# Two pre-norm graph layers: graph attention, then batch-normalised graph convolution

A Trainium2 kernel in Tile, and a series of changes to it. Each change is traced through the code, then its result is given.

`layers(False)` walks 16 graphs: `attention` emits scores, exponentials and value products in steps, while generators woven by `background` prepare later graphs and run the second layer's aggregation and `hidden` for the previous one. Inside `tc.manual_schedule` PE issues in the order in which the code writes its instructions; the other engines may be reordered, and Tile orders every tile's readers, writers and slots. In `layers` PSUM is split into four banks for scores, one for `o` and `sums`, one for `ot` and two of tag "mm" that all other matmuls and transposes share. The exponentials are taken without a row maximum, and the softmax sums' reciprocals are kept in `seen`. `second` applies the batch norms from `stats1` and `stats2`, and `flag` checks the range of `seen` so that a pass with a maximum repeats the work if a sum left it.

## The reference

~~~python
import numpy as np
import jax
import jax.numpy as jnp
def _softmax(x, axis=-1):
    return jax.nn.softmax(x, axis=axis)
def _gelu(x):
    return jax.nn.gelu(x, approximate=True)
def _silu(x):
    return jax.nn.silu(x)
def _sigmoid(x):
    return jax.nn.sigmoid(x)
def _layernorm(x, axis=-1, eps=1e-5):
    m = jnp.mean(x, axis=axis, keepdims=True)
    v = jnp.var(x, axis=axis, keepdims=True)
    return (x - m) / jnp.sqrt(v + eps)
def _scatter_add(tgt, idx, src, axis=0):
    return tgt.at[idx].add(src)
def _segment_sum(src, seg, n):
    return jax.ops.segment_sum(src, seg, n)
kernel_name = 'mk_adj_preln_d2_adj_256_8bd7a6'
def setup_inputs(seed: int = 0):
    np.random.seed(seed)
    _w = jnp.asarray
    def _rec_inputs():
        import jax
        import jax.numpy as jnp
        _gk = jax.random.key(seed)
        x = -0.0002928 + 1 * jax.random.normal(jax.random.fold_in(_gk, 1), (16, 1024, 256), jnp.float32)
        _a = jax.random.bernoulli(jax.random.fold_in(_gk, 2), 0.00390625, (1024, 1024))
        _a = jnp.logical_or(_a, jnp.swapaxes(_a, -1, -2))
        _a = jnp.logical_or(_a, jnp.eye(1024, dtype=bool))
        _af = _a.astype(jnp.float32)
        _af = _af * jax.random.uniform(jax.random.fold_in(_gk, 3), (1024, 1024), jnp.float32, 0.05, 5.06092)
        adj = _af
        return x, adj
    x, adj = _rec_inputs()
    def _L0_gnn_setup():
        import jax, jax.numpy as jnp
        import numpy as np
        HEADS = 4
        key = jax.random.key(seed)
        k1, k2, k3 = jax.random.split(key, 3)
        B, N, C = (16, 1024, 256)
        x = jax.random.normal(k1, (B, N, C), dtype=jnp.float32)
        para = jnp.ones((1, C, 32, 32), dtype=jnp.float32)
        adj = jax.random.normal(k2, (N, N), dtype=jnp.float32)
        kv_w = jax.random.normal(k3, (C, 2 * C), dtype=jnp.float32) * 0.02
        return {'x': x, 'para': para, 'adj': adj, 'kv_w': kv_w}
    _L0_gnn_all = _L0_gnn_setup()
    _L0_gnn_in = {k: v for k, v in _L0_gnn_all.items() if k in ('para', 'kv_w', )}
    del _L0_gnn_all
    def _L1_gnn_setup():
        import jax, jax.numpy as jnp
        import numpy as np
        EPS = 1e-05
        def _batchnorm(x, gamma, beta):
            mu = jnp.mean(x, axis=0)
            var = jnp.var(x, axis=0)
            return (x - mu) * jax.lax.rsqrt(var + EPS) * gamma + beta
        key = jax.random.key(seed)
        ks = jax.random.split(key, 4)
        b, n, d, h, o = (32, 2048, 256, 512, 256)
        features = jax.random.normal(ks[0], (b, n, d), dtype=jnp.float32)
        A = jax.random.uniform(ks[1], (n, n), dtype=jnp.float32)
        lim1 = float(np.sqrt(6.0 / (d + h)))
        W1 = jax.random.uniform(ks[2], (h, d), minval=-lim1, maxval=lim1, dtype=jnp.float32)
        b1 = jnp.zeros((h,), jnp.float32)
        lim2 = float(np.sqrt(6.0 / (h + o)))
        W2 = jax.random.uniform(ks[3], (o, h), minval=-lim2, maxval=lim2, dtype=jnp.float32)
        b2 = jnp.zeros((o,), jnp.float32)
        g1 = jnp.ones((h,), jnp.float32)
        be1 = jnp.zeros((h,), jnp.float32)
        g2 = jnp.ones((o,), jnp.float32)
        be2 = jnp.zeros((o,), jnp.float32)
        return {'features': features, 'A': A, 'W1': W1, 'b1': b1, 'g1': g1, 'be1': be1, 'W2': W2, 'b2': b2, 'g2': g2, 'be2': be2}
    _L1_gnn_all = _L1_gnn_setup()
    _L1_gnn_in = {k: v for k, v in _L1_gnn_all.items() if k in ('W1', 'b1', 'g1', 'be1', 'W2', 'b2', 'g2', 'be2', )}
    del _L1_gnn_all
    return {
        "x": x,
        "adj": adj,
        "L0_gnn_para": _L0_gnn_in["para"],
        "L0_gnn_kv_w": _L0_gnn_in["kv_w"],
        "L1_gnn_W1": _L1_gnn_in["W1"],
        "L1_gnn_b1": _L1_gnn_in["b1"],
        "L1_gnn_g1": _L1_gnn_in["g1"],
        "L1_gnn_be1": _L1_gnn_in["be1"],
        "L1_gnn_W2": _L1_gnn_in["W2"],
        "L1_gnn_b2": _L1_gnn_in["b2"],
        "L1_gnn_g2": _L1_gnn_in["g2"],
        "L1_gnn_be2": _L1_gnn_in["be2"],
    }
def reference(x, adj, L0_gnn_para, L0_gnn_kv_w, L1_gnn_W1, L1_gnn_b1, L1_gnn_g1, L1_gnn_be1, L1_gnn_W2, L1_gnn_b2, L1_gnn_g2, L1_gnn_be2):
    import jax
    import jax.numpy as jnp
    def _L0_gnn_ref(x, para, adj, kv_w):
        import jax, jax.numpy as jnp
        import numpy as np
        HEADS = 4
        B, N, C = x.shape
        h = HEADS
        hd = C // h
        fea = jnp.transpose(x, (0, 2, 1))
        c_adj = jnp.mean(fea, axis=1)
        diff = c_adj[:, None, :] - c_adj[:, :, None]
        A = jnp.abs(jnp.abs(jax.nn.sigmoid(diff) - 0.5) - 0.5) * 2.0
        A_s = (A + jnp.transpose(A, (0, 2, 1))) * 0.5
        Wg = adj[None, :, :] * A_s
        g = jnp.einsum('bcn,bnm->bcm', fea, Wg)
        g = jax.nn.relu(g * para.reshape(1, C, N))
        q = jnp.transpose(g, (0, 2, 1)).reshape(B, N, h, hd).transpose(0, 2, 1, 3)
        kv = (x @ kv_w).reshape(B, N, 2, h, hd).transpose(2, 0, 3, 1, 4)
        k, v = (kv[0], kv[1])
        scale = (1.0 + 1e-06) / (np.sqrt(hd) + 1e-06)
        attn = jax.nn.softmax(jnp.einsum('bhnd,bhmd->bhnm', q, k) * scale, axis=-1)
        out = jnp.einsum('bhnm,bhmd->bhnd', attn, v)
        return out.transpose(0, 2, 1, 3).reshape(B, N, C)
    def _L1_gnn_ref(features, A, W1, b1, g1, be1, W2, b2, g2, be2):
        import jax, jax.numpy as jnp
        import numpy as np
        EPS = 1e-05
        def _batchnorm(x, gamma, beta):
            mu = jnp.mean(x, axis=0)
            var = jnp.var(x, axis=0)
            return (x - mu) * jax.lax.rsqrt(var + EPS) * gamma + beta
        b, n, d = features.shape
        A_norm = A + jnp.eye(n, dtype=A.dtype)
        deg = jnp.sum(A_norm, axis=0) + jnp.sum(A_norm, axis=1) - jnp.diagonal(A_norm)
        dinv = jax.lax.rsqrt(deg)
        A_hat = A_norm * dinv[:, None] * dinv[None, :]
        agg = jnp.einsum('nm,bmd->bnd', A_hat, features)
        x = agg.reshape(-1, d)
        h = jax.nn.relu(_batchnorm(x @ W1.T + b1, g1, be1))
        out = h @ W2.T + b2
        out = _batchnorm(out, g2, be2)
        return out.reshape(b, n, -1)
    h = jnp.maximum(_layernorm(x, axis=-1), 0.0)
    x = x + _L0_gnn_ref(h, L0_gnn_para, adj, L0_gnn_kv_w)
    h = jnp.maximum(_layernorm(x, axis=-1), 0.0)
    x = x + _L1_gnn_ref(h, adj, L1_gnn_W1, L1_gnn_b1, L1_gnn_g1, L1_gnn_be1, L1_gnn_W2, L1_gnn_b2, L1_gnn_g2, L1_gnn_be2)
    return x
~~~

## The kernel

This version passes the check below.

~~~python
import math
from contextlib import ExitStack
import concourse.bass as bass
import concourse.tile as tile
from concourse import mybir
from concourse._compat import with_exitstack
from concourse.masks import make_identity
F32 = mybir.dt.float32
AF = mybir.ActivationFunctionType
ALU = mybir.AluOpType
AX = mybir.AxisListType
PSUM = bass.MemoryType.PSUM
DRAM = bass.MemoryType.DRAM
P = 128
HEADS = 4
EPS = 1e-5
@with_exitstack
def gnn_two_layers_kernel(
    ctx: ExitStack,
    tc: tile.TileContext,
    x: bass.AP,
    adj: bass.AP,
    adj_t: bass.AP,
    para: bass.AP,
    kv_w: bass.AP,
    w1_t: bass.AP,
    w2_t: bass.AP,
    vecs: bass.AP,
    out: bass.AP,
):
    nc = tc.nc
    B, N, C = x.shape
    H1 = w1_t.shape[1]
    NT = N // P
    CC = C // P
    HC = H1 // P
    HD = C // HEADS
    FB = 512
    NH = N // FB
    TH = 2
    NP = NT // TH
    HW = P // 2
    NG = NT // 2
    SCALE = (1.0 + 1e-06) / (math.sqrt(HD) + 1e-06)
    const = ctx.enter_context(tc.tile_pool(name="const", bufs=1))
    dram = ctx.enter_context(tc.tile_pool(name="dram", bufs=1, space=DRAM))
    ident = const.tile([P, P], F32, name="ident")
    make_identity(nc, ident)
    neg_half = const.tile([P, NT], F32, name="neg_half")
    nc.gpsimd.memset(neg_half, -0.5)
    vec = const.tile([P, 18], F32, name="vec")
    nc.sync.dma_start(out=vec, in_=vecs)
    b1, g1, be1 = (vec[:, i * HC : (i + 1) * HC] for i in range(3))
    b2, g2, be2 = (vec[:, 3 * HC + i * CC : 3 * HC + (i + 1) * CC] for i in range(3))
    stats1 = const.tile([P, HC, B * NH, 6], F32, name="stats1")
    stats2 = const.tile([P, CC, B * NH, 6], F32, name="stats2")
    x1_d = [dram.tile([P, NT, C], F32, name=f"x1_d{b}") for b in range(B)]
    aht_d = dram.tile([NH, NP, P, TH, FB], F32, name="aht_d")
    y1_d = [dram.tile([P, HC, FB], F32, name=f"y1_d{i}") for i in range(B * NH)]
    UNITS = B * CC * NH
    seen = const.tile([P, UNITS, FB // P, 2], F32, name="seen")
    ones = const.tile([P, 1], F32, name="ones")
    nc.gpsimd.memset(ones, 1.0)
    def rsqrt(dst, src, add, tmp):
        nc.gpsimd.tensor_scalar_add(tmp, src, add)
        nc.gpsimd.tensor_tensor(dst, tmp, neg_half[:, : dst.shape[1]], op=ALU.pow)
    def layers(shifted):
        kind = "s" if shifted else "f"
        st = ExitStack()
        big = st.enter_context(tc.tile_pool(name=f"big_{kind}", bufs=1))
        p1 = st.enter_context(tc.tile_pool(name=f"p1_{kind}", bufs=1))
        p2 = st.enter_context(tc.tile_pool(name=f"p2_{kind}", bufs=2))
        p3 = st.enter_context(tc.tile_pool(name=f"p3_{kind}", bufs=3))
        p4 = st.enter_context(tc.tile_pool(name=f"p4_{kind}", bufs=4))
        p5 = st.enter_context(tc.tile_pool(name=f"p5_{kind}", bufs=5))
        ps_sc = st.enter_context(tc.tile_pool(name=f"ps_sc_{kind}", bufs=2, space=PSUM))
        ps_o = st.enter_context(tc.tile_pool(name=f"ps_o_{kind}", bufs=1, space=PSUM))
        ps_t = st.enter_context(tc.tile_pool(name=f"ps_t_{kind}", bufs=1, space=PSUM))
        ps_mm = st.enter_context(tc.tile_pool(name=f"ps_mm_{kind}", bufs=2, space=PSUM))
        xs, hs, hts, ats, qs, ks, vs = {}, {}, {}, {}, {}, {}, {}
        csums, cbcs, weighted = {}, {}, {}
        complete = set()
        def bank(name):
            return ps_mm.tile([P, FB], F32, tag="mm", name=name)
        def product(dst, left, right, start, stop):
            for e in range(2):
                r = slice(e * HW, (e + 1) * HW)
                nc.tensor.matmul(dst[r], left[:, r], right, start=start, stop=stop)
        def load_x(b):
            xs[b] = p3.tile([P, NT, C], F32, tag="x", name=f"x_{b}")
            for half in range(2):
                t = slice(half * NT // 2, (half + 1) * NT // 2)
                nc.sync.dma_start(
                    out=xs[b][:, t], in_=x[b].rearrange("(t p) c -> p t c", p=P)[:, t]
                )
        def load_adj(q, th, name):
            t = p4.tile([P, TH, FB], F32, tag="adj", name=name)
            nc.sync.dma_start(
                out=t,
                in_=adj[th * TH * P : (th + 1) * TH * P, q * FB : (q + 1) * FB].rearrange(
                    "(t p) m -> p t m", p=P
                ),
            )
            return t
        load_x(0)
        kvw = big.tile([P, CC, 2 * C], F32, name="kvw")
        nc.sync.dma_start(out=kvw, in_=kv_w.rearrange("(k p) j -> p k j", p=P))
        para_sb = big.tile([P, CC, N], F32, name="para_sb")
        nc.sync.dma_start(out=para_sb, in_=para.rearrange("(k p) n -> p k n", p=P))
        w1 = big.tile([P, CC, H1], F32, name="w1")
        rows = big.tile([P, NH, NT], F32, name="rows")
        def broadcast_row(dst, col, name):
            for g in range(NT // 4):
                cb = p2.tile([P, 4, P], F32, tag="cb", name=f"cb_{name}_{g}")
                nc.vector.tensor_copy(
                    cb, col[:, 4 * g : 4 * g + 4].unsqueeze(2).to_broadcast([P, 4, P])
                )
                pt = bank(f"cbp_{name}_{g}")
                for j in range(4):
                    nc.tensor.transpose(pt[:, j * P : (j + 1) * P], cb[:, j, :], ident)
                nc.scalar.copy(dst[:, g * FB : (g + 1) * FB], pt)
                yield 0.5
        def load_adj_t(t, name):
            tile_ = p4.tile([P, N], F32, tag="adj", name=f"{name}_{t}")
            nc.sync.dma_start(out=tile_, in_=adj_t[t * P : (t + 1) * P, :])
            return tile_
        deg_sm = big.tile([P, 6, NT], F32, name="deg")
        row, diag, col, deg, tmp_deg, dinv = (deg_sm[:, i, :] for i in range(6))
        def degrees():
            nc.sync.dma_start(out=w1, in_=w1_t.rearrange("(k p) j -> p k j", p=P))
            nc.vector.tensor_reduce(row, rows.rearrange("p q t -> p t q"), AX.X, ALU.add)
            for t in range(NT):
                a = load_adj_t(t, "at1")
                db = p2.tile([P, P], F32, tag="cb", name=f"db_{t}")
                nc.vector.tensor_mul(db, a[:, t * P : (t + 1) * P], ident)
                nc.vector.tensor_reduce(diag[:, t : t + 1], db, AX.X, ALU.add)
                nc.vector.tensor_reduce(col[:, t : t + 1], a, AX.X, ALU.add)
                yield 0.0
            nc.vector.tensor_add(deg, col, row)
            nc.vector.tensor_sub(deg, deg, diag)
            rsqrt(dinv, deg, 1.0, tmp_deg)
            yield 0.0
        def graph():
            dbc = p1.tile([P, N], F32, tag="cbc", name="dbc")
            yield from broadcast_row(dbc, dinv, "deg")
            for t in range(NT):
                a = load_adj_t(t, "at2")
                blk = a[:, t * P : (t + 1) * P]
                nc.vector.tensor_add(blk, blk, ident)
                nc.vector.scalar_tensor_tensor(
                    a, a, dinv[:, t : t + 1], dbc, op0=ALU.mult, op1=ALU.mult
                )
                for g in range(NH):
                    nc.gpsimd.dma_start(
                        out=aht_d[g, t // TH, :, t % TH, :], in_=a[:, g * FB : (g + 1) * FB]
                    )
                yield 0.0
        def norm_relu(b, first):
            tag = "a" if first else "b"
            src = xs[b]
            st6 = p2.tile([P, NT, 6], F32, tag="st6", name=f"st6_{tag}_{b}")
            mv = p2.tile([P, NT, 2], F32, tag="mv", name=f"mv_{tag}_{b}")
            sm = p2.tile([P, 3, NT], F32, tag="lnsm", name=f"lnsm_{tag}_{b}")
            if first:
                csums[b] = p2.tile([P, NT], F32, tag="csum", name=f"csum_{b}")
            h = p2.tile([P, NT, C], F32, tag="h", name=f"h_{tag}_{b}")
            hs[tag, b] = h
            for half in range(2):
                ts = range(half * NT // 2, (half + 1) * NT // 2)
                sl = slice(ts[0], ts[-1] + 1)
                rstd, shift, tmp = (sm[:, i, sl] for i in range(3))
                for t in ts:
                    nc.vector.bn_stats(st6[:, t, :], src[:, t, :])
                    nc.vector.bn_aggr(mv[:, t, :], st6[:, t, :])
                rsqrt(rstd, mv[:, sl, 1], EPS, tmp)
                nc.vector.scalar_tensor_tensor(
                    shift, mv[:, sl, 0], -1.0, rstd, op0=ALU.mult, op1=ALU.mult
                )
                for t in ts:
                    nc.scalar.activation(
                        h[:, t, :],
                        src[:, t, :],
                        AF.Relu,
                        bias=sm[:, 1, t : t + 1],
                        scale=sm[:, 0, t : t + 1],
                        accum_out=csums[b][:, t : t + 1] if first else None,
                    )
                yield 0.0
        def transposed(b):
            h = hs["a", b]
            hts[b] = []
            for k in range(CC):
                ht = p3.tile([P, N], F32, tag="ht", name=f"ht_{b}_{k}")
                hts[b].append(ht)
                for g in range(NH):
                    pt = bank(f"htp_{b}_{k}_{g}")
                    for j in range(FB // P):
                        t = g * (FB // P) + j
                        nc.tensor.transpose(
                            pt[:, j * P : (j + 1) * P], h[:, t, k * P : (k + 1) * P], ident
                        )
                    copy = nc.scalar.copy if g else nc.vector.tensor_copy
                    copy(ht[:, g * FB : (g + 1) * FB], pt)
                    yield 0.5
        def weights(b, upto):
            csum, cbc = csums[b], cbcs[b]
            made = weighted.setdefault(b, [])
            while len(made) <= min(upto, NH * NP - 1):
                q, th = divmod(len(made), NP)
                a = load_adj(q, th, f"adj_{b}_{q}_{th}")
                w = p3.tile([P, TH, FB], F32, tag="w", name=f"w_{b}_{q}_{th}")
                if b == 0:
                    nc.vector.tensor_reduce(
                        rows[:, q, th * TH : (th + 1) * TH], a, AX.X, ALU.add
                    )
                for t in range(TH):
                    nc.scalar.activation(
                        w[:, t, :],
                        cbc[:, q * FB : (q + 1) * FB],
                        AF.Abs,
                        bias=csum[:, th * TH + t : th * TH + t + 1],
                        scale=-1.0,
                    )
                nc.scalar.activation(w, w, AF.Tanh, scale=-0.5 / C)
                nc.vector.scalar_tensor_tensor(w, w, 1.0, a, op0=ALU.add, op1=ALU.mult)
                made.append(w)
        def differences(b):
            cbcs[b] = p1.tile([P, N], F32, tag="cbc", name=f"cbc_{b}")
            yield from broadcast_row(cbcs[b], csums[b], f"c{b}")
            weights(b, 2)
        def queries(b):
            h = hs["a", b]
            qs[b] = [p4.tile([P, N], F32, tag="q", name=f"q_{b}_{k}") for k in range(CC)]
            for q in range(NH):
                cols = slice(q * FB, (q + 1) * FB)
                pgs = [bank(f"pg_{b}_{q}_{k}") for k in range(CC)]
                for th in range(NP):
                    i = q * NP + th
                    weights(b, i + 2)
                    for k in range(CC):
                        for j in range(TH):
                            t = th * TH + j
                            product(
                                pgs[k],
                                h[:, t, k * P : (k + 1) * P],
                                weighted[b][i][:, j, :],
                                t == 0,
                                t == NT - 1,
                            )
                        if th == NP - 1:
                            dst = qs[b][k][:, cols]
                            nc.vector.tensor_mul(dst, pgs[k], para_sb[:, k, cols])
                            nc.scalar.activation(dst, dst, AF.Relu, scale=SCALE)
                        yield 1.71
        def keys_values(b):
            ht = hts[b]
            ks[b] = [p4.tile([P, N], F32, tag="k", name=f"k_{b}_{k}") for k in range(CC)]
            for j in range(CC):
                for g in range(NH):
                    cols = slice(g * FB, (g + 1) * FB)
                    pk = bank(f"pk_{b}_{j}_{g}")
                    for k in range(CC):
                        product(
                            pk, kvw[:, k, j * P : (j + 1) * P], ht[k][:, cols], k == 0, k == CC - 1
                        )
                    nc.scalar.copy(ks[b][j][:, cols], pk)
                    yield 1.71
            vs[b] = [p4.tile([P, NT, P], F32, tag="v", name=f"v_{b}_{k}") for k in range(CC)]
            for g in range(NT // 2):
                pv = bank(f"pv_{b}_{g}").rearrange("p (j c) -> p j c", j=2)
                for j in range(2):
                    t = 2 * g + j
                    for k in range(CC):
                        product(
                            pv[:, j, :],
                            ht[k][:, t * P : (t + 1) * P],
                            kvw[:, k, C : 2 * C],
                            k == 0,
                            k == CC - 1,
                        )
                for k in range(CC):
                    nc.vector.tensor_copy(
                        vs[b][k][:, 2 * g : 2 * g + 2, :], pv[:, :, k * P : (k + 1) * P]
                    )
                yield 1.71
        def aggregate(b):
            h = hs["b", b]
            pieces = []
            def load(upto):
                while len(pieces) <= min(upto, NH * NP - 1):
                    g, th = divmod(len(pieces), NP)
                    a = p4.tile([P, TH, FB], F32, tag="adj", name=f"aht_{b}_{g}_{th}")
                    nc.sync.dma_start(out=a, in_=aht_d[g, th])
                    pieces.append(a)
            ats[b] = []
            for g in range(NH):
                at = p3.tile([P, CC, FB], F32, tag="ht", name=f"at_{b}_{g}")
                ats[b].append(at)
                pas = [bank(f"pa_{b}_{g}_{k}") for k in range(CC)]
                for th in range(NP):
                    i = g * NP + th
                    load(i + 2)
                    for k in range(CC):
                        for j in range(TH):
                            t = th * TH + j
                            product(
                                pas[k],
                                h[:, t, k * P : (k + 1) * P],
                                pieces[i][:, j, :],
                                t == 0,
                                t == NT - 1,
                            )
                        if th == NP - 1:
                            nc.vector.tensor_copy(at[:, k, :], pas[k])
                        yield 1.71
        def hidden(b):
            at = ats[b]
            parts = [(g, j) for g in range(NH) for j in range(HC)]
            if b == B - 1:
                parts.sort(key=lambda part: part[1])
            for g, j in parts:
                i = b * NH + g
                py = bank(f"py_{i}_{j}")
                for k in range(CC):
                    product(
                        py, w1[:, k, j * P : (j + 1) * P], at[g][:, k, :], k == 0, k == CC - 1
                    )
                y = p2.tile([P, FB], F32, tag="y", name=f"y_{i}_{j}")
                nc.scalar.activation(y, py, AF.Identity, bias=b1[:, j : j + 1])
                nc.vector.bn_stats(stats1[:, j, i, :], y)
                nc.gpsimd.dma_start(out=y1_d[i][:, j, :], in_=y)
                yield 1.71
        def normed(b):
            halves = norm_relu(b, False)
            for half in range(2):
                while (b, half) not in complete:
                    yield 0.1
                yield from halves if half else [next(halves)]
            nc.gpsimd.dma_start(out=x1_d[b], in_=xs[b])
        def load_and_norm(b):
            load_x(b)
            yield 0.0
            yield from norm_relu(b, True)
        def weave(main, *sides):
            side = (piece for part in sides for piece in part)
            for cost in main:
                yield cost + next(side, 0.0)
            yield from side
        def background(b):
            nothing = iter(())
            more = b + 1 < B
            if b == 0:
                yield from weave(queries(1), degrees())
                yield from weave(keys_values(1), graph())
                yield from load_and_norm(2)
            else:
                if more:
                    yield from weave(queries(b + 1), normed(b - 1))
                    yield from keys_values(b + 1)
                else:
                    yield from normed(b - 1)
                yield from weave(
                    aggregate(b - 1), load_and_norm(b + 2) if b + 2 < B else nothing
                )
            products = hidden(b - 1) if b > 0 else nothing
            for _ in range(HC):
                if b > 0:
                    yield next(products)
            if b + 2 < B:
                yield from differences(b + 2)
                yield from transposed(b + 2)
            yield from products
        def run(*parts):
            for part in parts:
                for _ in part:
                    pass
        def shifted_attention(b):
            for hd in range(HEADS):
                k, e = divmod(hd, 2)
                r = slice(e * HD, (e + 1) * HD)
                for t in range(NT):
                    name = f"{b}_{hd}_{t}"
                    sc = ps_sc.tile([P, N], F32, tag="sc", name=f"sc_{name}")
                    for g in range(NH):
                        nc.tensor.matmul(
                            sc[:, g * FB : (g + 1) * FB],
                            qs[b][k][r, t * P : (t + 1) * P],
                            ks[b][k][r, g * FB : (g + 1) * FB],
                            start=True,
                            stop=True,
                        )
                    sm = p2.tile([P, 3], F32, tag="smx", name=f"smx_{name}")
                    nc.vector.tensor_reduce(sm[:, 0:1], sc, AX.X, ALU.max, negate=True)
                    pr = p5.tile([P, N], F32, tag="p", name=f"p_{name}")
                    nc.scalar.activation(
                        pr, sc, AF.Exp, bias=sm[:, 0:1], accum_out=sm[:, 1:2]
                    )
                    nc.vector.reciprocal(sm[:, 2:3], sm[:, 1:2])
                    pt = p5.tile([P, N], F32, tag="p", name=f"pt_{name}")
                    for g in range(NH):
                        tp = bank(f"tp_{name}_{g}")
                        for j in range(FB // P):
                            m = g * (FB // P) + j
                            nc.tensor.transpose(
                                tp[:, j * P : (j + 1) * P], pr[:, m * P : (m + 1) * P], ident
                            )
                        nc.scalar.copy(pt[:, g * FB : (g + 1) * FB], tp)
                    po = bank(f"po_{name}")
                    for m in range(NT):
                        nc.tensor.matmul(
                            po[:, :HD],
                            pt[:, m * P : (m + 1) * P],
                            vs[b][k][:, m, r],
                            start=(m == 0),
                            stop=(m == NT - 1),
                        )
                    dst = xs[b][:, t, hd * HD : (hd + 1) * HD]
                    nc.vector.scalar_tensor_tensor(
                        dst, po[:, :HD], sm[:, 2:3], dst, op0=ALU.mult, op1=ALU.add
                    )
        def scores(b, k, f, g):
            made = []
            for m in (2 * g, 2 * g + 1):
                sc = ps_sc.tile([P, 2, FB], F32, tag="sc", name=f"sc_{b}_{k}_{f}_{m}")
                for e in range(2):
                    r = slice(e * HD, (e + 1) * HD)
                    nc.tensor.matmul(
                        sc[:, e, :],
                        ks[b][k][r, m * P : (m + 1) * P],
                        qs[b][k][r, f * FB : (f + 1) * FB],
                        start=True,
                        stop=True,
                    )
                pr = p5.tile([P, 2, FB], F32, tag="p", name=f"p_{b}_{k}_{f}_{m}")
                nc.scalar.activation(pr, sc, AF.Exp)
                made.append(pr)
            return made
        class Unit:
            def __init__(self, b, k, f):
                self.at = (b, k, f)
                self.name = f"{b}_{k}_{f}"
                self.acc = None
            def add(self, pr):
                if self.acc is None:
                    self.acc = p2.tile([P, 2, FB], F32, tag="acc", name=f"acc_{self.name}")
                    self.held = pr
                elif self.held is not None:
                    nc.vector.tensor_add(self.acc, self.held, pr)
                    self.held = None
                else:
                    nc.vector.tensor_add(self.acc, self.acc, pr)
            def values(self, g, prs):
                b, k, f = self.at
                if g == 0:
                    self.o = ps_o.tile([P, FB], F32, tag="o", name=f"o_{self.name}")
                for i, pr in enumerate(prs):
                    m = 2 * g + i
                    for e in range(2):
                        r = slice(e * HD, (e + 1) * HD)
                        nc.tensor.matmul(
                            self.o[r, :],
                            vs[b][k][:, m, r],
                            pr[:, e, :],
                            start=(m == 0),
                            stop=(m == NT - 1),
                        )
                if g == NG - 1:
                    self.os = p2.tile([P, FB], F32, tag="os", name=f"os_{self.name}")
                    nc.scalar.copy(self.os, self.o)
            def finish(self):
                b, k, f = self.at
                J = FB // P
                sums = ps_o.tile([P, J, 2], F32, tag="o", name=f"sums_{self.name}")
                for j in range(J):
                    for e in range(2):
                        nc.tensor.matmul(
                            sums[:, j, e : e + 1],
                            self.acc[:, e, j * P : (j + 1) * P],
                            ones,
                            start=True,
                            stop=True,
                        )
                inv = seen[:, (b * CC + k) * NH + f]
                nc.vector.reciprocal(inv, sums)
                pt = ps_t.tile([P, FB], F32, tag="ot", name=f"ot_{self.name}")
                for j in range(J):
                    nc.tensor.transpose(
                        pt[:, j * P : (j + 1) * P], self.os[:, j * P : (j + 1) * P], ident
                    )
                nc.vector.tensor_mul(
                    self.os.rearrange("p (j e c) -> p j e c", e=2, c=HD),
                    pt.rearrange("p (j e c) -> p j e c", e=2, c=HD),
                    inv.unsqueeze(3).to_broadcast([P, J, 2, HD]),
                )
                dst = xs[b][:, f * J : (f + 1) * J, k * P : (k + 1) * P]
                nc.vector.tensor_add(dst, self.os.rearrange("p (j c) -> p j c", c=P), dst)
                if k == CC - 1:
                    complete.add((b, f))
        def attention():
            units = [Unit(b, k, f) for b in range(B) for k in range(CC) for f in range(NH)]
            steps = [(u, g) for u in units for g in range(NG)]
            per_graph = CC * NH * NG
            before = ended = None
            bg, done, total = iter(()), 0.0, 0.0
            for s in range(len(steps) + 2):
                adds = []
                if s < len(steps):
                    unit, g = steps[s]
                    b = unit.at[0]
                    if s % per_graph == 0:
                        run(bg)
                        bg, done = background(b), 0.0
                        total = 41.0 * (b + 1 < B) + 41.0 * (b > 0) + 3.0 * (b + 2 < B)
                        total -= 12.0 * (b == B - 1)
                    made = scores(*unit.at, g)
                    adds = list(made)
                    due = total * (s % per_graph + 1) / per_graph
                else:
                    due += 3.0
                if ended is not None:
                    ended.finish()
                    if (B - 1, ended.at[2]) in complete:
                        yield
                ended = None
                if before is not None:
                    (last, g_last), prs = before
                    last.values(g_last, prs)
                    if g_last == NG - 1:
                        ended = last
                while done < due:
                    cost = next(bg, None)
                    if adds:
                        unit.add(adds.pop(0))
                    if cost is None:
                        break
                    done += cost
                for pr in adds:
                    unit.add(pr)
                before = (steps[s], made) if s < len(steps) else None
            run(bg)
        with st:
            if shifted:
                for b in range(B):
                    if b == 0:
                        run(norm_relu(0, True))
                    else:
                        run(load_and_norm(b))
                    run(differences(b), transposed(b), queries(b))
                    if b == 0:
                        run(degrees(), graph())
                    run(keys_values(b))
                    shifted_attention(b)
                    complete.update((b, half) for half in range(2))
                    run(normed(b), aggregate(b), hidden(b))
            else:
                with tc.manual_schedule(engines={mybir.EngineType.PE}):
                    run(norm_relu(0, True), differences(0), transposed(0), keys_values(0))
                    run(weave(queries(0), load_and_norm(1)), differences(1), transposed(1))
                    end = normed(B - 1)
                    for _ in attention():
                        next(end)
                    run(end, aggregate(B - 1), hidden(B - 1))
    def second(kind, midway=None):
        st = ExitStack()
        wp = st.enter_context(tc.tile_pool(name=f"wp_{kind}", bufs=1))
        yp = st.enter_context(tc.tile_pool(name=f"yp_{kind}", bufs=1))
        xp = st.enter_context(tc.tile_pool(name=f"xp_{kind}", bufs=5))
        io = st.enter_context(tc.tile_pool(name=f"io_{kind}", bufs=3))
        ps = st.enter_context(tc.tile_pool(name=f"ps_{kind}", bufs=4, space=PSUM))
        def affine(stats, gamma, beta, n, name):
            mv = wp.tile([P, n, 2], F32, name=f"mv_{name}")
            sm = wp.tile([P, 4, n], F32, name=f"sm_{name}")
            for j in range(n):
                nc.vector.bn_aggr(mv[:, j, :], stats[:, j].rearrange("p a s -> p (a s)"))
            s, sh, rstd, tmp = (sm[:, i, :] for i in range(4))
            rsqrt(rstd, mv[:, :, 1], EPS, tmp)
            nc.vector.tensor_mul(s, rstd, gamma)
            nc.vector.tensor_mul(sh, mv[:, :, 0], s)
            nc.vector.tensor_sub(sh, beta, sh)
            return s, sh
        xos = []
        def load_x1():
            b = len(xos)
            pool, tag = (xp, "xo") if b % 8 < 5 else (io, "yin")
            xo = pool.tile([P, NT, C], F32, tag=tag, name=f"xo_{kind}_{b}")
            nc.sync.dma_start(out=xo, in_=x1_d[b])
            xos.append(xo)
        with st:
            w2 = wp.tile([P, HC, C], F32, name="w2")
            nc.sync.dma_start(out=w2, in_=w2_t.rearrange("(k p) c -> p k c", p=P))
            s1, sh1 = affine(stats1, g1, be1, HC, "1")
            y2 = [yp.tile([P, CC, N], F32, name=f"y2_{kind}_{b}") for b in range(B)]
            for i in range(B * NH):
                b, g = divmod(i, NH)
                y = io.tile([P, HC, FB], F32, tag="yin", name=f"yin_{kind}_{i}")
                nc.sync.dma_start(out=y, in_=y1_d[i])
                for j in range(HC):
                    nc.scalar.activation(
                        y[:, j, :],
                        y[:, j, :],
                        AF.Relu,
                        bias=sh1[:, j : j + 1],
                        scale=s1[:, j : j + 1],
                    )
                for k in range(CC):
                    pz = ps.tile([P, FB], F32, tag="pz", name=f"pz_{kind}_{i}_{k}")
                    for j in range(HC):
                        nc.tensor.matmul(
                            pz,
                            w2[:, j, k * P : (k + 1) * P],
                            y[:, j, :],
                            start=(j == 0),
                            stop=(j == HC - 1),
                        )
                    dst = y2[b][:, k, g * FB : (g + 1) * FB]
                    nc.vector.tensor_scalar_add(dst, pz, b2[:, k : k + 1])
                    nc.vector.bn_stats(stats2[:, k, i, :], dst)
                if i % 4 == 3 and len(xos) < 5:
                    load_x1()
                if i == B * NH // 2 and midway is not None:
                    midway(ps.tile([P, FB], F32, tag="pz", name=f"good_{kind}")[:, 0:1])
            s2, sh2 = affine(stats2, g2, be2, CC, "2")
            for b in range(B):
                while len(xos) < min(b + 8, B):
                    load_x1()
                xo = xos[b]
                for k in range(CC):
                    nc.scalar.activation(
                        y2[b][:, k, :],
                        y2[b][:, k, :],
                        AF.Identity,
                        bias=sh2[:, k : k + 1],
                        scale=s2[:, k : k + 1],
                    )
                for g in range(NT // 2):
                    pt = ps.tile([P, 2, C], F32, tag="pz", name=f"pt_{kind}_{b}_{g}")
                    for j in range(2):
                        t = 2 * g + j
                        for k in range(CC):
                            nc.tensor.transpose(
                                pt[:, j, k * P : (k + 1) * P],
                                y2[b][:, k, t * P : (t + 1) * P],
                                ident,
                            )
                    dst = xo[:, 2 * g : 2 * g + 2, :]
                    nc.vector.tensor_add(dst, pt, dst)
                nc.gpsimd.dma_start(out=out[b].rearrange("(t p) c -> p t c", p=P), in_=xo)
    fp = ctx.enter_context(tc.tile_pool(name="fp", bufs=1))
    bad = fp.tile([1, 1], mybir.dt.int32, name="bad")
    def flag(good):
        ext = fp.tile([P, 4], F32, name="ext")
        flat = seen.rearrange("p u j e -> p (u j e)")
        nc.vector.tensor_reduce(ext[:, 0:1], flat, AX.X, ALU.max)
        nc.vector.tensor_reduce(ext[:, 1:2], flat, AX.X, ALU.min)
        nc.vector.tensor_scalar(ext[:, 0:1], ext[:, 0:1], 1e25, None, op0=ALU.is_le)
        nc.vector.tensor_scalar(ext[:, 1:2], ext[:, 1:2], 1e-30, None, op0=ALU.is_ge)
        nc.vector.tensor_mul(ext[:, 2:3], ext[:, 0:1], ext[:, 1:2])
        nc.tensor.matmul(good[0:1, :], ext[:, 2:3], ones, start=True, stop=True)
        nc.vector.tensor_scalar(bad, good[0:1, :], -1.0, float(P), op0=ALU.mult, op1=ALU.add)
    layers(False)
    second("f", flag)
    again = nc.values_load(bad[0:1, 0:1], min_val=0, max_val=P)
    with tc.If(again > 0):
        layers(True)
        second("s")
def kernel(**inputs):
    import numpy as _np
    import concourse.bacc as _bacc
    from concourse.bass_utils import run_bass_kernel_spmd as _run
    a = {k: _np.asarray(v) for k, v in inputs.items()}
    B, N, C = a["x"].shape
    def columns(v):
        return v.reshape(-1, P).T
    arrays = {
        "x": a["x"],
        "adj": a["adj"],
        "adj_t": a["adj"].T,
        "para": a["L0_gnn_para"].reshape(C, N),
        "kv_w": a["L0_gnn_kv_w"],
        "w1_t": a["L1_gnn_W1"].T,
        "w2_t": a["L1_gnn_W2"].T,
        "vecs": _np.concatenate(
            [columns(a["L1_gnn_" + n]) for n in ("b1", "g1", "be1", "b2", "g2", "be2")], axis=1
        ),
    }
    arrays = {f"in_{k}_dram": _np.ascontiguousarray(v) for k, v in arrays.items()}
    nc = _bacc.Bacc("TRN2", target_bir_lowering=False, num_devices=1)
    args = [
        nc.dram_tensor(k, v.shape, mybir.dt.from_np(v.dtype), kind="ExternalInput").ap()
        for k, v in arrays.items()
    ]
    args.append(nc.dram_tensor("out_0_dram", (B, N, C), F32, kind="ExternalOutput").ap())
    with tile.TileContext(nc) as tc:
        gnn_two_layers_kernel(tc, *args)
    r = _run(nc, [arrays], core_ids=[0])
    return r.results[0]["out_0_dram"]
~~~

## The check

Each version is built for the chip and then run in the instruction-level simulator with its race detector on. The run must end, and the outputs must be finite and agree with the reference within bounds. A version can fail by a data race (a PSUM bank conflict among them), a semaphore race, a deadlock, NaN or inf, wrong values, a read of memory that it has not written, or a refusal by the build. The simulator fills memory that was never written with NaN and refuses most reads of bytes that still belong to an earlier tile. Tile gives a tile its slot at its first write; tiles of one tag take their slots in the order in which the code first writes them, while other ready work may be reordered; a deadlock over slots is found when the kernel is built.

## Change 1, to the kernel above

~~~diff
--- before.py
+++ after.py
@@ -317,7 +317,7 @@
             at = ats[b]
             parts = [(g, j) for g in range(NH) for j in range(HC)]
             if b == B - 1:
-                parts.sort(key=lambda part: part[1])
+                parts.sort(key=lambda part: part[1] + 1.5 * part[0])
             for g, j in parts:
                 i = b * NH + g
                 py = bank(f"py_{i}_{j}")
@@ -325,7 +325,7 @@
                     product(
                         py, w1[:, k, j * P : (j + 1) * P], at[g][:, k, :], k == 0, k == CC - 1
                     )
-                y = p2.tile([P, FB], F32, tag="y", name=f"y_{i}_{j}")
+                y = p4.tile([P, FB], F32, tag="y", name=f"y_{i}_{j}")
                 nc.scalar.activation(y, py, AF.Identity, bias=b1[:, j : j + 1])
                 nc.vector.bn_stats(stats1[:, j, i, :], y)
                 nc.gpsimd.dma_start(out=y1_d[i][:, j, :], in_=y)
~~~

For the last graph, `hidden` now orders its `(g, j)` parts by `part[1] + 1.5 * part[0]`, and the `y` tiles come from `p4` instead of `p2`, giving four slots. Two things are to be checked: whether all SBUF pools open in `layers` still fit with the larger `y` tag, and whether the new order visits every pair once, with matching slots of `stats1` and `y1_d`.

`y` is `[P, FB]` in F32, 2,048 bytes per partition, so its four slots in `p4` take 8,192 bytes. With tiles padded to 32 bytes, the rest open in `layers(False)` is `const` 7,328, `big` 16,640, `p1` 4,096, `p2` without `y` 33,536, `p3` 49,152, the other `p4` tags 65,536, `p5` 20,480 and `fp` 64. The sum is 205,024 bytes. The Trainium skill's page "SBUF — State Buffer" leaves about 208 KiB, or 212,992 bytes, per partition, so all pools fit. `layers(True)` has neither `acc` nor `os` and needs less.

The sort keys are 0, 1, 2, 3 for `g` = 0 and 1.5, 2.5, 3.5, 4.5 for `g` = 1. Sorting permutes the list of eight pairs, so each pair occurs once. `i = b * NH + g` is 30 or 31, and `stats1[:, j, i, :]` and `y1_d[i][:, j, :]` are indexed from the pair itself, whatever its position. `aggregate(B - 1)` runs out before `hidden(B - 1)`, so both `at[g]` are written, and each `py` bank has its reader before the next part asks for one.

Verdict: it passes the check.

Result: the version passed the check.

## Change 2, to the kernel above

~~~diff
--- before.py
+++ after.py
@@ -78,8 +78,7 @@
         ps_t = st.enter_context(tc.tile_pool(name=f"ps_t_{kind}", bufs=1, space=PSUM))
         ps_mm = st.enter_context(tc.tile_pool(name=f"ps_mm_{kind}", bufs=2, space=PSUM))
         xs, hs, hts, ats, qs, ks, vs = {}, {}, {}, {}, {}, {}, {}
-        csums, cbcs, weighted = {}, {}, {}
-        complete = set()
+        norms, csums, cbcs, weighted = {}, {}, {}, {}
         def bank(name):
             return ps_mm.tile([P, FB], F32, tag="mm", name=name)
         def product(dst, left, right, start, stop):
@@ -120,17 +119,17 @@
                     nc.tensor.transpose(pt[:, j * P : (j + 1) * P], cb[:, j, :], ident)
                 nc.scalar.copy(dst[:, g * FB : (g + 1) * FB], pt)
                 yield 0.5
-        def load_adj_t(t, name):
-            tile_ = p4.tile([P, N], F32, tag="adj", name=f"{name}_{t}")
-            nc.sync.dma_start(out=tile_, in_=adj_t[t * P : (t + 1) * P, :])
-            return tile_
-        deg_sm = big.tile([P, 6, NT], F32, name="deg")
-        row, diag, col, deg, tmp_deg, dinv = (deg_sm[:, i, :] for i in range(6))
-        def degrees():
+        def graph():
             nc.sync.dma_start(out=w1, in_=w1_t.rearrange("(k p) j -> p k j", p=P))
+            def load(t, name):
+                tile_ = p4.tile([P, N], F32, tag="adj", name=f"{name}_{t}")
+                nc.sync.dma_start(out=tile_, in_=adj_t[t * P : (t + 1) * P, :])
+                return tile_
+            sm = big.tile([P, 6, NT], F32, name="deg")
+            row, diag, col, deg, tmp, dinv = (sm[:, i, :] for i in range(6))
             nc.vector.tensor_reduce(row, rows.rearrange("p q t -> p t q"), AX.X, ALU.add)
             for t in range(NT):
-                a = load_adj_t(t, "at1")
+                a = load(t, "at1")
                 db = p2.tile([P, P], F32, tag="cb", name=f"db_{t}")
                 nc.vector.tensor_mul(db, a[:, t * P : (t + 1) * P], ident)
                 nc.vector.tensor_reduce(diag[:, t : t + 1], db, AX.X, ALU.add)
@@ -138,13 +137,12 @@
                 yield 0.0
             nc.vector.tensor_add(deg, col, row)
             nc.vector.tensor_sub(deg, deg, diag)
-            rsqrt(dinv, deg, 1.0, tmp_deg)
+            rsqrt(dinv, deg, 1.0, tmp)
             yield 0.0
-        def graph():
             dbc = p1.tile([P, N], F32, tag="cbc", name="dbc")
             yield from broadcast_row(dbc, dinv, "deg")
             for t in range(NT):
-                a = load_adj_t(t, "at2")
+                a = load(t, "at2")
                 blk = a[:, t * P : (t + 1) * P]
                 nc.vector.tensor_add(blk, blk, ident)
                 nc.vector.scalar_tensor_tensor(
@@ -331,11 +329,7 @@
                 nc.gpsimd.dma_start(out=y1_d[i][:, j, :], in_=y)
                 yield 1.71
         def normed(b):
-            halves = norm_relu(b, False)
-            for half in range(2):
-                while (b, half) not in complete:
-                    yield 0.1
-                yield from halves if half else [next(halves)]
+            yield from norm_relu(b, False)
             nc.gpsimd.dma_start(out=x1_d[b], in_=xs[b])
         def load_and_norm(b):
             load_x(b)
@@ -350,8 +344,8 @@
             nothing = iter(())
             more = b + 1 < B
             if b == 0:
-                yield from weave(queries(1), degrees())
-                yield from weave(keys_values(1), graph())
+                yield from weave(queries(1), graph())
+                yield from keys_values(1)
                 yield from load_and_norm(2)
             else:
                 if more:
@@ -440,6 +434,7 @@
                 self.at = (b, k, f)
                 self.name = f"{b}_{k}_{f}"
                 self.acc = None
+                self.ends = k == CC - 1
             def add(self, pr):
                 if self.acc is None:
                     self.acc = p2.tile([P, 2, FB], F32, tag="acc", name=f"acc_{self.name}")
@@ -494,8 +489,6 @@
                 )
                 dst = xs[b][:, f * J : (f + 1) * J, k * P : (k + 1) * P]
                 nc.vector.tensor_add(dst, self.os.rearrange("p (j c) -> p j c", c=P), dst)
-                if k == CC - 1:
-                    complete.add((b, f))
         def attention():
             units = [Unit(b, k, f) for b in range(B) for k in range(CC) for f in range(NH)]
             steps = [(u, g) for u in units for g in range(NG)]
@@ -519,7 +512,7 @@
                     due += 3.0
                 if ended is not None:
                     ended.finish()
-                    if (B - 1, ended.at[2]) in complete:
+                    if ended.at[0] == B - 1 and ended.ends:
                         yield
                 ended = None
                 if before is not None:
@@ -547,10 +540,9 @@
                         run(load_and_norm(b))
                     run(differences(b), transposed(b), queries(b))
                     if b == 0:
-                        run(degrees(), graph())
+                        run(graph())
                     run(keys_values(b))
                     shifted_attention(b)
-                    complete.update((b, half) for half in range(2))
                     run(normed(b), aggregate(b), hidden(b))
             else:
                 with tc.manual_schedule(engines={mybir.EngineType.PE}):
~~~

The change merges `degrees` into `graph`, weaves all of it with `queries(1)`, removes the `complete` set and its waits in `normed`, and adds an unused `norms`. Two things are to be checked: whether `broadcast_row` in `graph` can get its `mm` banks and `cbc` slot while `queries(1)` is under way, and whether `normed(b - 1)` reads each half of `xs[b - 1]` only after `finish` has updated it.

`weave` advances its side once after each advance of its main part. `queries(1)` yields eight times per `q`; `graph` yields eight times in its degree loop and once after `rsqrt`. Advances nine and ten of `queries(1)` start `pg_1_1_0` and `pg_1_1_1`, which fill both "mm" slots. Advance ten of `graph` then enters `broadcast_row` and writes the transposes into `cbp_deg_0`. The `cbc` slot can come free: weight piece 7, the last reader of `cbc_1`, takes the `w` slot of piece 4, already consumed.

The bank cannot. PE's order is fixed, so these transposes precede the products with `th` 1 to 3. They wait for one of two banks; a bank is freed by `nc.vector.tensor_mul(dst, pgs[k], para_sb[:, k, cols])`; that needs the product with `t == NT - 1`, behind the transposes. The circle is closed.

The last `finish` of graph `b - 1` is written in the second step of graph `b`. The first step, for `b` = 1 with 85/16 = 5.3 due at 1.71 each, already advances `normed(b - 1)` through both halves. That second fault spoils values, but slots are checked at the build, before any value exists.

Verdict: it deadlocks.

Result: the version deadlocked.

~~~text
DeadlockException: Deadlock detected!
Tile x_3_1683 (needed by I-1684, InstDMACopy from kernel.py::92) is waiting for a slot of tag 'x' of pool 'p3_f' (bufs=3); all of that tag's slots are held by x_0_157, x_1_350, x_2_1178.
Tile cb_c2_0_1219 (needed by I-1220, InstTensorCopy from kernel.py::114) is waiting for a slot of tag 'cb' of pool 'p2_f' (bufs=2); all of that tag's slots are held by cb_deg_0_807, cb_deg_1_842.
Tile cbp_deg_0_809 (needed by I-810, InstMatmult from kernel.py::119) is waiting for a slot of tag 'mm' of pool 'ps_mm_f' (bufs=2); all of that tag's slots are held by pg_1_1_0_752, pg_1_1_1_753.
Tile at2_4_967 (needed by I-968, InstDMACopy from kernel.py::126) is waiting for a slot of tag 'adj' of pool 'p4_f' (bufs=4); all of that tag's slots are held by at2_0_870, at2_1_881, at2_2_908, at2_3_954.
[cut]
~~~

## Change 3, to the kernel above

~~~diff
--- before.py
+++ after.py
@@ -487,13 +487,8 @@
                     nc.tensor.transpose(
                         pt[:, j * P : (j + 1) * P], self.os[:, j * P : (j + 1) * P], ident
                     )
-                nc.vector.tensor_mul(
-                    self.os.rearrange("p (j e c) -> p j e c", e=2, c=HD),
-                    pt.rearrange("p (j e c) -> p j e c", e=2, c=HD),
-                    inv.unsqueeze(3).to_broadcast([P, J, 2, HD]),
-                )
                 dst = xs[b][:, f * J : (f + 1) * J, k * P : (k + 1) * P]
-                nc.vector.tensor_add(dst, self.os.rearrange("p (j c) -> p j c", c=P), dst)
+                nc.vector.tensor_add(dst, pt.rearrange("p (j c) -> p j c", c=P), dst)
                 if k == CC - 1:
                     complete.add((b, f))
         def attention():
@@ -501,7 +496,7 @@
             steps = [(u, g) for u in units for g in range(NG)]
             per_graph = CC * NH * NG
             before = ended = None
-            bg, done, total = iter(()), 0.0, 0.0
+            bg, done, total, top = iter(()), 0.0, 0.0, False
             for s in range(len(steps) + 2):
                 adds = []
                 if s < len(steps):
~~~

The change removes the `tensor_mul` by `inv` in `finish`, adds the transposed PSUM tile `pt` directly to `xs[b]`, and introduces an unused variable `top`. Two things are to be checked: whether `tensor_add` reads `pt` in the same layout as `dst` with no more than one PSUM input, and whether the values in `pt` are already divided by their softmax sums when they are added.

`pt` is `[P, FB]`, and `pt.rearrange("p (j c) -> p j c", c=P)` is `[P, 4, 128]`; `dst` takes four row tiles and 128 columns of `xs[b]`, also `[P, 4, 128]`. After the transposes, partitions are rows and columns are the two heads' 64 channels, which is the order in `dst`. Only `pt` lies in PSUM, and the Trainium skill's page "PSUM — Partial Sum Buffer" allows VectorE one such input. Layout and operands hold.

`values` accumulates `vs` times `pr`, where `pr` is `AF.Exp` of the scores with no division. `nc.scalar.copy(self.os, self.o)` copies that sum, and the transposes only move it. The sums of the exponentials reach `inv` by `nc.vector.reciprocal(inv, sums)`, but no line of `finish` now reads `inv`. Each row therefore enters `xs[b]` multiplied by its softmax sum.

`flag` tests only the range of `seen`. Keys near 0.2 (`kv_w` scaled by 0.02) and queries near nine give scores of a few units, tens at the extreme, so sums of 1,024 exponentials stay far inside 1e-25 to 1e30. The second pass is not taken, and the unnormalised attention reaches `out`.

Verdict: it gives wrong values.

Result: the version gave wrong values.

~~~text
output 0 (16, 1024, 256): relative error 9.503e+04 (under 2e-2 is asked for); farthest at (1, 384, 65): 114158776.0 for 0.2274276614189148
~~~

## Change 4, to the kernel above

~~~diff
--- before.py
+++ after.py
@@ -120,17 +120,17 @@
                     nc.tensor.transpose(pt[:, j * P : (j + 1) * P], cb[:, j, :], ident)
                 nc.scalar.copy(dst[:, g * FB : (g + 1) * FB], pt)
                 yield 0.5
-        def load_adj_t(t, name):
-            tile_ = p4.tile([P, N], F32, tag="adj", name=f"{name}_{t}")
-            nc.sync.dma_start(out=tile_, in_=adj_t[t * P : (t + 1) * P, :])
-            return tile_
-        deg_sm = big.tile([P, 6, NT], F32, name="deg")
-        row, diag, col, deg, tmp_deg, dinv = (deg_sm[:, i, :] for i in range(6))
-        def degrees():
+        def graph():
             nc.sync.dma_start(out=w1, in_=w1_t.rearrange("(k p) j -> p k j", p=P))
+            def load(t, name):
+                tile_ = p4.tile([P, N], F32, tag="adj", name=f"{name}_{t}")
+                nc.sync.dma_start(out=tile_, in_=adj_t[t * P : (t + 1) * P, :])
+                return tile_
+            sm = big.tile([P, 6, NT], F32, name="deg")
+            row, diag, col, deg, tmp, dinv = (sm[:, i, :] for i in range(6))
             nc.vector.tensor_reduce(row, rows.rearrange("p q t -> p t q"), AX.X, ALU.add)
             for t in range(NT):
-                a = load_adj_t(t, "at1")
+                a = load(t, "at1")
                 db = p2.tile([P, P], F32, tag="cb", name=f"db_{t}")
                 nc.vector.tensor_mul(db, a[:, t * P : (t + 1) * P], ident)
                 nc.vector.tensor_reduce(diag[:, t : t + 1], db, AX.X, ALU.add)
@@ -138,13 +138,12 @@
                 yield 0.0
             nc.vector.tensor_add(deg, col, row)
             nc.vector.tensor_sub(deg, deg, diag)
-            rsqrt(dinv, deg, 1.0, tmp_deg)
+            rsqrt(dinv, deg, 1.0, tmp)
             yield 0.0
-        def graph():
             dbc = p1.tile([P, N], F32, tag="cbc", name="dbc")
             yield from broadcast_row(dbc, dinv, "deg")
             for t in range(NT):
-                a = load_adj_t(t, "at2")
+                a = load(t, "at2")
                 blk = a[:, t * P : (t + 1) * P]
                 nc.vector.tensor_add(blk, blk, ident)
                 nc.vector.scalar_tensor_tensor(
@@ -331,11 +330,7 @@
                 nc.gpsimd.dma_start(out=y1_d[i][:, j, :], in_=y)
                 yield 1.71
         def normed(b):
-            halves = norm_relu(b, False)
-            for half in range(2):
-                while (b, half) not in complete:
-                    yield 0.1
-                yield from halves if half else [next(halves)]
+            yield from norm_relu(b, False)
             nc.gpsimd.dma_start(out=x1_d[b], in_=xs[b])
         def load_and_norm(b):
             load_x(b)
@@ -350,8 +345,8 @@
             nothing = iter(())
             more = b + 1 < B
             if b == 0:
-                yield from weave(queries(1), degrees())
-                yield from weave(keys_values(1), graph())
+                yield from weave(queries(1), graph())
+                yield from keys_values(1)
                 yield from load_and_norm(2)
             else:
                 if more:
@@ -440,6 +435,7 @@
                 self.at = (b, k, f)
                 self.name = f"{b}_{k}_{f}"
                 self.acc = None
+                self.ends = k == CC - 1
             def add(self, pr):
                 if self.acc is None:
                     self.acc = p2.tile([P, 2, FB], F32, tag="acc", name=f"acc_{self.name}")
@@ -494,8 +490,6 @@
                 )
                 dst = xs[b][:, f * J : (f + 1) * J, k * P : (k + 1) * P]
                 nc.vector.tensor_add(dst, self.os.rearrange("p (j c) -> p j c", c=P), dst)
-                if k == CC - 1:
-                    complete.add((b, f))
         def attention():
             units = [Unit(b, k, f) for b in range(B) for k in range(CC) for f in range(NH)]
             steps = [(u, g) for u in units for g in range(NG)]
@@ -519,7 +513,7 @@
                     due += 3.0
                 if ended is not None:
                     ended.finish()
-                    if (B - 1, ended.at[2]) in complete:
+                    if ended.at[0] == B - 1 and ended.ends:
                         yield
                 ended = None
                 if before is not None:
@@ -547,10 +541,9 @@
                         run(load_and_norm(b))
                     run(differences(b), transposed(b), queries(b))
                     if b == 0:
-                        run(degrees(), graph())
+                        run(graph())
                     run(keys_values(b))
                     shifted_attention(b)
-                    complete.update((b, half) for half in range(2))
                     run(normed(b), aggregate(b), hidden(b))
             else:
                 with tc.manual_schedule(engines={mybir.EngineType.PE}):
~~~

The change folds `degrees` into `graph`, weaves the whole with `queries(1)` ahead of `keys_values(1)`, and lets `normed` run both halves without consulting `complete`. Two things are to be checked: whether every `finish` that adds to `xs[b - 1]` precedes the read of that half by `normed(b - 1)`, and whether the `mm` banks held by `queries(1)` can be released before `broadcast_row` in `graph` needs one.

The last unit of graph `b - 1` is `k` = 1, `f` = 1. Its final `values` is written in the first step of graph `b`, and its `finish` in the second. In the first step `due` is 85/16 = 5.3 for `b` = 1, and each advance of `weave(queries(b + 1), normed(b - 1))` costs 1.71, so four advances are made. The first reads half 0, finished earlier; the second reads half 1, before the `tensor_add` that completes it is written. `normed` therefore takes stale rows, a fault of values.

`queries(1)` yields eight times per `q`, and the merged `graph` yields nine times before `broadcast_row`. After advance ten of `queries(1)`, `pg_1_1_0` and `pg_1_1_1` have been started by `th` = 0 and hold both "mm" slots, and the next PE instructions are the transposes into `cbp_deg_0`. They need a third bank. A `pg` bank is freed only after its `tensor_mul`, which waits for the product with `t == NT - 1`. PE's order is fixed and that product is written behind the transposes, so neither can go first. This circle is found when the kernel is built, before the stale read can yield a value.

Verdict: it deadlocks.

Result: the version deadlocked.

~~~text
DeadlockException: Deadlock detected!
Tile x_3_1683 (needed by I-1684, InstDMACopy from kernel.py::93) is waiting for a slot of tag 'x' of pool 'p3_f' (bufs=3); all of that tag's slots are held by x_0_157, x_1_350, x_2_1178.
Tile cb_c2_0_1219 (needed by I-1220, InstTensorCopy from kernel.py::115) is waiting for a slot of tag 'cb' of pool 'p2_f' (bufs=2); all of that tag's slots are held by cb_deg_0_807, cb_deg_1_842.
Tile cbp_deg_0_809 (needed by I-810, InstMatmult from kernel.py::120) is waiting for a slot of tag 'mm' of pool 'ps_mm_f' (bufs=2); all of that tag's slots are held by pg_1_1_0_752, pg_1_1_1_753.
Tile at2_4_967 (needed by I-968, InstDMACopy from kernel.py::127) is waiting for a slot of tag 'adj' of pool 'p4_f' (bufs=4); all of that tag's slots are held by at2_0_870, at2_1_881, at2_2_908, at2_3_954.
[cut]
~~~
